# A change to a kernel

A Trainium2 kernel in Tile for eight cores. Each change is traced through the code before it is run; then its result is given, and at the end why.

## The inputs

From the reference program:

~~~python
kernel_name = 'mk_seq_preln_d1_jaxref_r8_267e6a'
~~~

The reference program's inputs, by name, type and shape, before any split over the cores:

~~~text
L0_attn_x: bfloat16 [32, 256, 128]
L0_attn_Wz: bfloat16 [128, 128]
L0_attn_bz: bfloat16 [128]
L0_attn_Wh: bfloat16 [128, 128]
L0_attn_bh: bfloat16 [128]
L0_ffn_ln_g: bfloat16 [128]
L0_ffn_ln_b: bfloat16 [128]
L0_ffn_abel_w: bfloat16 [128, 128]
L0_ffn_abel_b: bfloat16 [128]
L0_ffn_gate_w_moe: bfloat16 [128, 8]
L0_ffn_gate_b_moe: bfloat16 [8]
L0_ffn_w1: bfloat16 [8, 128, 512]
L0_ffn_b1: bfloat16 [8, 512]
L0_ffn_w2: bfloat16 [8, 512, 128]
L0_ffn_b2: bfloat16 [8, 128]
L0_ffn_gens: bfloat16 [3, 128, 128]
L0_ffn_mix_w: bfloat16 [256, 1]
L0_ffn_mix_b: bfloat16 [1]
~~~

## The kernel

This version passes the check below. Parts that the changes do not touch are left out, as marked.

~~~python
import concourse.bass as bass
import concourse.tile as tile
from concourse import mybir
from concourse.replica_groups import get_cc_xor_peer_info
F32 = mybir.dt.float32
BF16 = mybir.dt.bfloat16
U32 = mybir.dt.uint32
I32 = mybir.dt.int32
ET = mybir.EngineType
ENG = [ET.PE, ET.Activation, ET.DVE, ET.Pool, ET.SP]
AF = mybir.ActivationFunctionType
OP = mybir.AluOpType
EPS = 1e-5
NB = 4
TICK, TICK0 = 3.4133, 1.587
LEAD = 0.3
LIM = 4.0
NT = 3
C = 64
def input_shard_spec():
    return {"L0_attn_x": (("core_a", "core_b", "hbm"), None, None)}
PRIO = {}
LAT = {("PE", "PE"): 0.0, ("PE", "ACT"): 0.197, ("PE", "DVE"): 0.196, ("DVE", "DVE"): 0.127, ("DVE", "ACT"): 0.128, ("DVE", "PE"): 0.165,
       ("DVE", "Pool"): 0.155, ("Pool", "DVE"): 0.07, ("Pool", "Pool"): 0.095, ("Pool", "ACT"): 0.08, ("Pool", "PE"): 0.12,
       ("ACT", "DVE"): 0.152, ("ACT", "PE"): 0.17, ("ACT", "Pool"): 0.15, ("ACT", "ACT"): 0.1}
class Plan:
    def __init__(self, slots, ready, free):
        self.ops, self.writer, self.slots = [], {}, slots
        self.ready, self.free = ready, free
    def op(self, eng, dur, fn, r=(), w=(), pr=0, alloc=None, rel=None, lat=0.0, alt=(), seq=()):
        deps = []
        for k in r:
            deps.append(self.writer[k] if k in self.writer else float(self.ready[k]))
        seq = [self.writer[k] for k in seq]
        alloc, rel = [(v,) if isinstance(v, str) else tuple(v or ()) for v in (alloc, rel)]
        if w:
            pr = PRIO.get(w[0], pr)
        o = dict(eng=eng, dur=dur, name=w[0] if w else "", fn=fn, opts=[(eng, dur, fn), *alt], deps=deps, seq=seq, pr=(pr, len(self.ops)), alloc=alloc, rel=rel, lat=lat)
        self.ops.append(o)
        for k in w:
            self.writer[k] = o
        return o
    def order(self):
        free = dict(self.free)
        slots = {k: [0.0] * n for k, n in self.slots.items()}
        left, users, ready, done = {}, {}, [], []
        ops = [o for o in self.ops if o["pr"][0] < 60]
        for o in ops:
            ds = [d for d in o["deps"] + o["seq"] if isinstance(d, dict)]
            left[id(o)] = len(ds)
            o["t0"] = max([0.0] + [d for d in o["deps"] if isinstance(d, float)])
            o["at"] = [o["t0"]] * len(o["opts"])
            for d in ds:
                users.setdefault(id(d), []).append(o)
            if not ds:
                ready.append(o)
        rate, cols = [1.2, 1.2], [0.0, 2000.0]
        while ready:
            best, cand = None, []
            for o in ready:
                if not all(slots[k] for k in o["alloc"]):
                    continue
                ts = max((min(slots[k]) for k in o["alloc"]), default=0.0)
                end = None
                for k, (eng, dur, fn) in enumerate(o["opts"]):
                    t = max(ts, free[eng], o["at"][k])
                    if end is None or t + dur < end - 1e-9:
                        end, st, pick = t + dur, t, k
                cand.append((st, pick, o))
                if best is None or st < best:
                    best, be = st, o["opts"][pick][0]
            assert best is not None, "no operation can start"
            t, pick, o = min((c for c in cand if c[0] <= best + 0.03 and c[2]["opts"][c[1]][0] == be), key=lambda c: c[2]["pr"])
            o["eng"], dur, o["fn"] = o["opts"][pick]
            if be == "PE":
                k = int((t - TICK0) // TICK)
                while len(rate) <= k + 1:
                    m = len(rate) - 1
                    rate.append(1.2 if cols[m] < 3150 else 2.4 if rate[m] == 1.2 else 1.95)
                    cols.append(0.0)
                cols[k + 1] += 1950 * dur
                dur *= 1.95 / rate[k + 1]
            o["start"], o["end"] = t, t + dur
# ... lines 84 to 89 left out
            done.append(o)
            for u in users.get(id(o), ()):
                left[id(u)] -= 1
                for k, (eng, _, _) in enumerate(u["opts"]):
                    u["at"][k] = max(u["at"][k], o["end"] + o["lat"] + (LAT.get((be, eng), 0.15) if o in u["deps"] else 0.0))
                if not left[id(u)]:
                    ready.append(u)
        assert len(done) == len(ops), "an operation waits for itself"
        return sorted(done, key=lambda o: o["start"])
def kernel(tc, ins, outs):
    nc = tc.nc
# ... lines 101 to 103 left out
    with (
        tc.sbuf_pool(name="const", bufs=1) as cp,
        tc.sbuf_pool(name="work", bufs=2) as wp,
        tc.tile_pool(name="scratch", bufs=1, space=bass.MemoryType.DRAM) as dp,
# ... lines 108 to 111 left out
    ):
        nc.scalar.preload_act_table_set("gelu_and_others")
        xt = [cp.tile([128, 2, 128], BF16, name=f"x{b}") for b in range(NB)]
        xv = [x_in[b].rearrange("(p j) d -> p j d", j=2) for b in range(NB)]
        wzr = cp.tile([128, 128], BF16, name="wzr")
        whr = cp.tile([128, 128], BF16, name="whr")
        gens = cp.tile([128, 3, 128], BF16, name="gens")
        awg = cp.tile([128, 136], BF16, name="awg")
        bzr = cp.tile([1, 128], BF16, name="bzr")
        bias = cp.tile([128, 136], BF16, name="bias")
        rows = cp.tile([5, 128], BF16, name="rows")
        b1r = cp.tile([8, 512], BF16, name="b1r")
        hmb = cp.tile([128, 1], BF16, name="hmb")
        b2z = cp.tile([128, 2, 128], BF16, name="b2z")
        w1a, w2a = cp.tile([128, 8, 512], BF16, name="w1a"), cp.tile([128, 8, 512], BF16, name="w2a")
        w1 = [w1a[:, 4 * q:4 * q + 4, :] for q in range(2)]
        w2 = [w2a[:, 4 * q:4 * q + 4, :].rearrange("p e (c d) -> p e c d", c=4) for q in range(2)]
        ones_f = cp.tile([128, 128], F32, name="ones_f")
        ident = cp.tile([128, 128], BF16, name="ident")
        mhalf = cp.tile([128, 4], F32, name="mhalf")
        ones = cp.tile([128, 128], BF16, name="ones")
        half = cp.tile([128, 256], BF16, name="half")
        kw = [cp.tile([128, 128], BF16, name=f"kw{h}") for h in range(2)]
        umat = cp.tile([128, 128], BF16, name="umat")
        iota8 = cp.tile([128, 8], F32, name="iota8")
        iotac = cp.tile([128, C], BF16, name="iotac")
        sidx = cp.tile([128, 1], F32, name="sidx")
# ... lines 139 to 144 left out
        nc.vector.memset(half[:], 0.5)
        nc.gpsimd.affine_select(out=ident[:], in_=ones_f[:], pattern=[[-1, 128]], base=0,
                                channel_multiplier=1, compare_op=OP.is_equal, fill=0.0)
        cI = cp.tile([128, NT, 128], BF16, name="cI")
        mTx = [cp.tile([128, 2, 2, 128], BF16, name=f"mTx{h}") for h in range(2)]
# ... lines 150 to 168 left out
        warm = psh.tile([128, 512], F32, tag="h", name="warm")
# ... lines 170 to 183 left out
        K = Plan(dict(t0=1, z0=1, t1=1, z1=1, h=2, y=2, hh=4), ready, eng0)
        D = {}
        V, S, G, T = nc.vector, nc.scalar, nc.gpsimd, nc.tensor
        def pe(cols, n=1):
            return (max(cols, 50) / 1.95 + 6 * n) / 1000.0
        wT = cp.tile([128, 2, 128], BF16, name="wT")
        cols = cp.tile([128, 8], F32, name="cols")
        b1c = cp.tile([128, 4, 8], F32, name="b1c")
        hmf = cp.tile([128, 1], F32, name="hmf")
        m2c = cp.tile([128, 1], BF16, name="m2c")
        NI = cp.tile([128, 129], BF16, name="NI")
        def f():
            D["wps"] = psf.tile([128, 2, 128], BF16, tag="z1", name="wps")
            T.transpose(D["wps"][:, 0, :], wzr[:], ident[:])
            T.transpose(D["wps"][:, 1, :], whr[:], ident[:])
# ... lines 199 to 201 left out
        def f():
            D["bzp"] = psf.tile([128, 1], F32, tag="t1", name="bzp")
            T.matmul(D["bzp"][:], bzr[:], half[0:1, 0:1], start=True, stop=True)
        K.op("PE", 0.15, f, r=["bz"], w=["bzp"], pr=0.5, alloc="t1")
        K.op("DVE", 0.07, lambda: V.tensor_copy(out=cols[:, 5:6], in_=D["bzp"][:]), r=["bzp"], w=["hbz"], pr=0.5, rel="t1")
        def f():
            D["cps"] = psf.tile([128, 8], BF16, tag="z0", name="cps")
            T.transpose(D["cps"][:, 0:5], rows[:], ident[0:5, 0:5])
# ... lines 210 to 216 left out
        def f():
            G.affine_select(out=umat[:], in_=ones_f[:], pattern=[[1, 128]], base=0, channel_multiplier=-1, compare_op=OP.is_ge, fill=0.0)
            G.iota(iota8[:], [[1, 8]], base=0, channel_multiplier=0, allow_small_or_imprecise_dtypes=True)
            G.iota(iotac[:], [[1, C]], base=1, channel_multiplier=0, allow_small_or_imprecise_dtypes=True)
            G.iota(sidx[:], [[0, 1]], base=1, channel_multiplier=1, allow_small_or_imprecise_dtypes=True)
# ... lines 222 to 224 left out
        def f():
            D["b1p"] = psf.tile([128, 4, 8], BF16, tag="z1", name="b1p")
            b1v = b1r[:].rearrange("e (p c) -> e c p", c=4)
            for c in range(4):
                T.transpose(D["b1p"][:, c, :], b1v[:, c, :], ident[0:8, 0:8])
        K.op("PE", 0.2, f, r=["b1r", "ident"], w=["b1p"], pr=6, alloc="z1")
        K.op("DVE", 0.1, lambda: V.tensor_copy(out=b1c[:], in_=D["b1p"][:]), r=["b1p"], w=["b1c"], pr=5, rel="z1")
        xnT = cp.tile([128, 1024], BF16, name="xnT")
        m8 = [cp.tile([128, 4, 8], F32, name=f"m8_{h}") for h in range(2)]
        ix = [cp.tile([128, 4, 8], U32, name=f"ix_{h}") for h in range(2)]
        xh, abT, base = {}, {}, {}
        def front(b, pr, early):
# ... lines 237 to 239 left out
            mk = lambda k, s, d: cp.tile(s, d, name=f"{k}{b}")
# ... lines 241 to 265 left out
            def f():
                D[n("tp")] = psf.tile([128, 2, 128], BF16, tag=t_, name="tp")
                for j in range(2):
                    T.transpose(D[n("tp")][:, j, :], xn[:, j, :], ident[:])
            op("PE", pe(256, 2), f, r=[n("xn0"), n("xn1"), "ident"], w=[n("tp")], pr=pr, alloc=t_)
            op("ACT", 0.264, lambda: S.activation(x1T[:].rearrange("d p j -> d j p"), D[n("tp")][:], AF.Copy), r=[n("tp")], w=[n("x1T")], pr=pr, rel=t_,
               alt=[("DVE", 0.331, lambda: V.tensor_copy(out=x1T[:].rearrange("d p j -> d j p"), in_=D[n("tp")][:]))])
            rhs = x1T[:].rearrange("d p j -> d (p j)")
            def f():
                D[n("zh")] = psf.tile([128, 2, 256], F32, tag=z_, name="zh")
                T.matmul(D[n("zh")][:, 0, :], wT[:, 0, :], rhs, start=True, stop=True)
            op("PE", pe(256), f, r=[n("x1T"), "wT"], w=[n("zh0")], pr=pr, alloc=z_)
            def f():
                T.matmul(D[n("zh")][:, 1, :], wT[:, 1, :], rhs, start=True, stop=False)
                T.matmul(D[n("zh")][:, 1, :], bias[:, 0:128], half[:], start=False, stop=True)
            op("PE", pe(512, 2), f, r=[n("zh0"), "bh"], w=[n("zh1")], pr=pr)
            op("ACT", 0.358, lambda: S.activation(th[:], D[n("zh")][:, 0, :], AF.Tanh, bias=cols[:, 5:6], scale=0.5),
               r=[n("zh0"), "hbz", n("zh1")], w=[n("th")], pr=pr)
            op("Pool", 0.363, lambda: G.tensor_scalar(out=aa[:], in0=th[:], scalar1=-0.5, scalar2=0.5 + 1e-8, op0=OP.mult, op1=OP.add),
               r=[n("th")], w=[n("aa")], pr=pr)
            op("DVE", 0.335, lambda: V.scalar_tensor_tensor(out=bb[:], in0=th[:], scalar=1.0, in1=D[n("zh")][:, 1, :], op0=OP.add, op1=OP.mult),
               r=[n("th"), n("zh1")], w=[n("bb")], pr=pr, rel=z_)
            op("DVE", 0.582, lambda: V.tensor_tensor_scan(out=hs[:], data0=aa[:], data1=bb[:], initial=0.0, op0=OP.mult, op1=OP.add),
               r=[n("aa"), n("bb")], w=[n("hs")], pr=pr)
            hv = hs[:].rearrange("e (p j) -> e j p", j=2)
            def f():
                D[n("hp")] = psf.tile([128, 2, 128], F32, tag=t_, name="hp")
                for j in range(2):
                    T.matmul(D[n("hp")][:, j, :], ident[:], x[:, j, :], start=True, stop=False)
                    T.matmul(D[n("hp")][:, j, :], hv[:, j, :], ident[:], start=False, stop=True)
            op("PE", pe(512, 4), f, r=[n("hs"), "ident"], w=[n("hp")], pr=pr, alloc=t_)
            for j in range(2):
                op("DVE", 0.202, lambda j=j: V.bn_stats(out=st2[:, j, :], in_=D[n("hp")][:, j, :]), r=[n("hp")], w=[n(f"st2{j}")], pr=pr)
            for j in range(2):
                op("DVE", 0.075, lambda j=j: V.bn_aggr(out=mv2[:, j, :], in_=st2[:, j, :]), r=[n(f"st2{j}")], w=[n(f"mv2{j}")], pr=pr)
            op("DVE", 0.07, lambda: V.tensor_scalar(out=v2[:, 0:2], in0=mv2[:, :, 1], scalar1=1.0 + EPS, scalar2=EPS * EPS, op0=OP.mult, op1=OP.add),
               r=[n("mv20"), n("mv21")], w=[n("v2")], pr=pr)
            op("Pool", 0.664, lambda: G.tensor_tensor(out=r2[:, 0:2], in0=v2[:, 0:2], in1=mhalf[:, 0:2], op=OP.pow), r=[n("v2")], w=[n("r2")], pr=pr)
            op("DVE", 0.07, lambda: V.tensor_scalar(out=v2[:, 2:4], in0=mv2[:, :, 1], scalar1=EPS, scalar2=None, op0=OP.add),
               r=[n("r2")], w=[n("v2b")], pr=pr + 4)
            op("Pool", 0.664, lambda: G.tensor_tensor(out=r2[:, 2:4], in0=v2[:, 2:4], in1=mhalf[:, 0:2], op=OP.pow), r=[n("v2b")], w=[n("r2b")], pr=pr + 4.5)
            nm2 = mk("nm2_", [128, 2], F32)
            if early:
                op("DVE", 0.07, lambda: V.scalar_tensor_tensor(out=nm2[:], in0=mv2[:, :, 0], scalar=-1.0, in1=r2[:, 0:2], op0=OP.mult, op1=OP.mult), r=[n("r2")], w=[n("nm2")], pr=pr)
                op("ACT", 0.36, lambda: S.activation(xh[b][:, 1, :], D[n("hp")][:, 1, :], AF.Identity, scale=r2[:, 1:2], bias=nm2[:, 1:2]),
                   r=[n("nm2"), n("mv20"), n("mv21")], w=[n("xh1")], pr=pr)
            for j in range(1 if early else 2):
                op("DVE", 0.256, lambda j=j: V.tensor_scalar(out=xh[b][:, j, :], in0=D[n("hp")][:, j, :], scalar1=mv2[:, j, 0:1], scalar2=r2[:, j:j + 1],
                                                             op0=OP.subtract, op1=OP.mult), r=[n("r2")], w=[n(f"xh{j}")], pr=pr,
                   rel=t_ if j else None, seq=[n("xh0")] if j else ())
            if early:
                op("PE", 0.001, lambda: None, r=[n("xh0"), n("xh1")], w=[n("xhx")], pr=pr, rel=t_)
            def f():
                D[n("tp2")] = psf.tile([128, 256], BF16, tag=t_, name="tp2")
                for j in range(2):
                    T.transpose(D[n("tp2")][:, j * 128:(j + 1) * 128], xh[b][:, j, :], ident[:])
            op("PE", pe(256, 2), f, r=[n("xh0"), n("xh1")], w=[n("tp2")], pr=pr, alloc=t_)
            nT = xnT[:, b * 256:(b + 1) * 256]
            op("ACT", 0.45, lambda: S.activation(nT, D[n("tp2")][:], AF.Identity, scale=cols[:, 0:1], bias=cols[:, 1:2]),
               r=[n("tp2"), "cols"], w=[n("xnT")], pr=pr, rel=t_,
               alt=[("DVE", 0.319, lambda: V.tensor_scalar(out=nT, in0=D[n("tp2")][:], scalar1=cols[:, 0:1], scalar2=cols[:, 1:2], op0=OP.mult, op1=OP.add))])
            def f():
                D[n("ag")] = psf.tile([128, 2, 8], F32, tag=t_, name="ag")
                for j in range(2):
                    T.matmul(D[n("ag")][:, j, :], xnT[:, b * 256 + j * 128: b * 256 + (j + 1) * 128], awg[:, 128:136], start=True, stop=False)
                    T.matmul(D[n("ag")][:, j, :], ones[:], bias[:, 128:136], start=False, stop=True)
            op("PE", 0.14, f, r=[n("xnT"), "awg", "bias"], w=[n("ag")], pr=pr, alloc=t_)
            def f():
                D[n("at")] = psf.tile([128, 256], F32, tag=z_, name="at")
                T.matmul(D[n("at")][:], awg[:, 0:128], nT, start=True, stop=True)
            op("PE", pe(256), f, r=[n("xnT"), "awg"], w=[n("at")], pr=pr + 0.2, alloc=z_)
            h, q = b // 2, 2 * (b % 2)
            def f():
                for j in range(2):
                    V.max(out=m8[h][:, q + j, :], in_=D[n("ag")][:, j, :])
                for j in range(2):
                    V.max_index(out=ix[h][:, q + j, :], in_max=m8[h][:, q + j, :], in_values=D[n("ag")][:, j, :])
            op("DVE", 0.3, f, r=[n("ag")], w=[n("ix")], pr=pr, rel=t_)
            op("ACT", 0.358, lambda: S.activation(abT[b][:].rearrange("p j d -> p (j d)"), D[n("at")][:], AF.Gelu, bias=cols[:, 4:5]),
               r=[n("at")], w=[n("abT")], pr=pr + 0.3, rel=z_)
            def f():
                G.tensor_scalar(out=r1p[:], in0=r2[:, 2:4], scalar1=1.0, scalar2=1.0, op0=OP.mult, op1=OP.add)
                G.tensor_tensor(out=mr[:], in0=v2[:, 0:2], in1=r2[:, 0:2], op=OP.mult)
                G.tensor_tensor(out=mr[:], in0=mr[:], in1=r1p[:], op=OP.mult)
            op("Pool", 0.55, f, r=[n("r2b")], w=[n("mr")], pr=pr + 5)
            for j in range(2):
                op("Pool", 0.421, lambda j=j: G.tensor_scalar(out=bs[:, j, :], in0=xh[b][:, j, :], scalar1=mr[:, j:j + 1], scalar2=mv2[:, j, 0:1],
                                                              op0=OP.mult, op1=OP.add), r=[n("mr"), n(f"xh{j}")], w=[n(f"bs{j}")], pr=pr + 5)
            def f():
                D[n("bp")] = psy.tile([128, 2, 128], F32, tag="y", name="bp")
                for j in range(2):
                    T.matmul(D[n("bp")][:, j, :], abT[b][:, j, :], ident[:], start=True, stop=True)
            op("PE", pe(256, 2), f, r=[n("abT"), n("bs0"), n("bs1")], w=[n("bp")], pr=pr + 6, alloc="y")
            op("DVE", 0.335, lambda: V.tensor_tensor(out=base[b][:], in0=D[n("bp")][:], in1=bs[:], op=OP.add), r=[n("bp"), n("bs0"), n("bs1")], w=[n("base")],
               pr=pr + 5.5, rel="y")
        kd = [dp.tile([128, 128], BF16, name=f"kd{h}") for h in range(2)]
        kb = [cp.tile([128, 2, 1024], BF16, name=f"kb{h}") for h in range(2)]
        keyv = [kw[h][:].rearrange("p (j b q) -> p b j q", j=2, b=2) for h in range(2)]
        kT = [cp.tile([128, 128], BF16, name=f"kT{h}") for h in range(2)]
        fl = cp.tile([1, 8], F32, name="fl")
        fi = cp.tile([1, 1], I32, name="fi")
        def route(h, pr):
            n = lambda k: f"{k}.h{h}"
            mkt = lambda k, s, d: cp.tile(s, d, name=f"{k}h{h}")
            ixf, oh, mk = mkt("ixf", [128, 4, 2], F32), mkt("oh", [128, 4, 2, 8], F32), mkt("mk", [128, 4, 8], BF16)
            dl, tw, ww, ow = mkt("dl", [128, 4], F32), mkt("tw", [128, 4], F32), mkt("ww", [128, 4, 2], F32), mkt("ow", [128, 4, 2, 8], F32)
            op = K.op
            ixs = [f"ix.{2 * h}", f"ix.{2 * h + 1}"]
            op("DVE", 0.075, lambda: V.tensor_copy(out=ixf[:], in_=ix[h][:, :, 0:2]), r=ixs, w=[n("ixf")], pr=pr)
            op("DVE", 0.075, lambda: V.tensor_tensor(out=dl[:], in0=m8[h][:, :, 0], in1=m8[h][:, :, 1], op=OP.subtract), r=ixs, w=[n("dl")], pr=pr)
            op("ACT", 0.097, lambda: S.activation(tw[:], dl[:], AF.Tanh, scale=0.5), r=[n("dl")], w=[n("tw")], pr=pr)
            op("DVE", 0.135, lambda: V.tensor_tensor(out=oh[:], in0=iota8[:].unsqueeze(1).unsqueeze(1).to_broadcast([128, 4, 2, 8]),
                                                     in1=ixf[:].unsqueeze(3).to_broadcast([128, 4, 2, 8]), op=OP.is_equal), r=[n("ixf"), "iota"], w=[n("oh")], pr=pr)
            op("DVE", 0.102, lambda: V.tensor_tensor(out=mk[:], in0=oh[:, :, 0, :], in1=oh[:, :, 1, :], op=OP.add), r=[n("oh")], w=[n("mk")], pr=pr)
            def f():
                D[n("cum")] = psf.tile([128, 2, 4, 8], F32, tag="t0", name="cum")
                T.matmul(D[n("cum")][:, 0].rearrange("p a e -> p (a e)"), umat[:], mk[:].rearrange("p a e -> p (a e)"), start=True, stop=True)
                T.matmul(D[n("cum")][0:1, 1].rearrange("p a e -> p (a e)"), ones[:, 0:1], mk[:].rearrange("p a e -> p (a e)"), start=True, stop=True)
            op("PE", 0.05, f, r=[n("mk"), "iota"], w=[n("cum")], pr=pr, alloc="t0")
            def f():
                V.tensor_scalar(out=ww[:, :, 0], in0=tw[:], scalar1=0.5, scalar2=0.5, op0=OP.mult, op1=OP.add)
                V.tensor_scalar(out=ww[:, :, 1], in0=tw[:], scalar1=-0.5, scalar2=0.5, op0=OP.mult, op1=OP.add)
            op("DVE", 0.142, f, r=[n("tw")], w=[n("ww")], pr=pr + 1.5)
            op("DVE", 0.102, lambda: V.tensor_tensor(out=keyv[h][:, :, :, 0:8], in0=D[n("cum")][:, 0].rearrange("p (b j) e -> p b j e", b=2),
                                                     in1=mk[:].rearrange("p (b j) e -> p b j e", b=2), op=OP.mult), r=[n("cum")], w=[n("key")], pr=pr)
            op("DVE", 0.1, lambda: V.tensor_reduce(out=fl[0:1, h:h + 1], in_=D[n("cum")][0:1, 1].rearrange("p a e -> p (a e)"), axis=mybir.AxisListType.X, op=OP.max),
               r=[n("cum")], w=[n("fl")], pr=pr + 0.1, rel="t0", seq=[n("key")])
            op("DVE", 0.135, lambda: V.tensor_tensor(out=ow[:], in0=oh[:], in1=ww[:].unsqueeze(3).to_broadcast([128, 4, 2, 8]), op=OP.mult),
               r=[n("ww")], w=[n("ow")], pr=pr + 1.5)
            owv = ow[:].rearrange("p (b j) k e -> p b j k e", b=2)
            op("DVE", 0.102, lambda: V.tensor_tensor(out=keyv[h][:, :, :, 8:16], in0=owv[:, :, :, 0, :], in1=owv[:, :, :, 1, :], op=OP.add),
               r=[n("ow"), n("key")], w=[n("wk")], pr=pr + 1.5)
            def f():
                D[n("kp")] = psf.tile([128, 128], BF16, tag="t1", name="kp")
                T.transpose(D[n("kp")][:], kw[h][:], ident[:])
            op("PE", pe(128), f, r=[n("wk")], w=[n("kp")], pr=pr + 1.5, alloc="t1")
            op("ACT", 0.158, lambda: S.activation(kT[h][:], D[n("kp")][:], AF.Copy), r=[n("kp")], w=[n("kT")], pr=pr + 1.5, rel="t1",
               alt=[("DVE", 0.198, lambda: V.tensor_copy(out=kT[h][:], in_=D[n("kp")][:]))])
            op("SP", 0.6, lambda: nc.sync.dma_start(out=kd[h][:, :], in_=kT[h][:]), r=[n("kT")], w=[n("kd")], pr=pr, lat=2.0)
            def f():
                for j in range(2):
                    src = kd[h][64 * j:64 * j + 64, :].rearrange("(b q) t -> b q t", b=2)[:, 0:8, :].rearrange("b q t -> b (q t)")
                    nc.sync.dma_start(out=kb[h][64 * j:64 * j + 64], in_=src.unsqueeze(0).to_broadcast([64, 2, 1024]))
            op("SP", 1.2, f, r=[n("kd")], w=[n("kb")], pr=pr, lat=3.0)
        mT = [cp.tile([128, 2, 2, 128], BF16, name=f"mT{h}") for h in range(2)]
        xga = cp.tile([128, 8, 2, 4, C], BF16, name="xga")
        wsl = cp.tile([128, 8, 4], F32, name="wsl")
        ysb = cp.tile([128, 8, 4, 128], BF16, name="ysb")
        def gather(h, pr, pool):
            n = lambda k: f"{k}.h{h}"
            D[n("P")] = cp.tile([128, 4, 8, C], BF16, name=f"P{h}")
            P = D[n("P")]
            xg = xga[:, :, h]
            for a in range(4):
                b, j = 2 * h + a // 2, a % 2
                gt = f"z{a % 2}" if h else "h"
                i0 = iotac[:].unsqueeze(1).to_broadcast([128, 8, C])
                i1 = keyv[h][:, a // 2, j, 0:8].unsqueeze(2).to_broadcast([128, 8, C])
                if a in pool:
                    K.op("Pool", 1.0, lambda a=a, i0=i0, i1=i1: G.tensor_tensor(out=P[:, a], in0=i0, in1=i1, op=OP.subtract), r=[n("key")], w=[n(f"Pd{a}")], pr=pr)
                    K.op("DVE", 0.2, lambda a=a: V.tensor_scalar(out=P[:, a].rearrange("p e s -> p (e s)"), in0=P[:, a].rearrange("p e s -> p (e s)"), scalar1=0.0,
                                                                 scalar2=None, op0=OP.is_equal), r=[n(f"Pd{a}")], w=[n(f"P{a}")], pr=pr)
                else:
                    K.op("DVE", 0.602, lambda a=a, i0=i0, i1=i1: V.tensor_tensor(out=P[:, a], in0=i0, in1=i1, op=OP.is_equal), r=[n("key")], w=[n(f"P{a}")], pr=pr)
                def f(a=a, b=b, j=j, gt=gt):
                    D[n(f"gp{a}")] = (psf if h else psh).tile([128, 8, C], F32, tag=gt, name="gp")
                    T.matmul(D[n(f"gp{a}")][:].rearrange("p e s -> p (e s)"), xh[b][:, j, :], P[:, a].rearrange("p e s -> p (e s)"), start=True, stop=True)
                K.op("PE", pe(512), f, r=[n(f"P{a}"), f"xh{j}.{b}"], w=[n(f"gp{a}")], pr=pr, alloc=gt)
                K.op("ACT", 0.664, lambda a=a: S.activation(xg[:, :, a, :], D[n(f"gp{a}")][:], AF.Identity, scale=cols[:, 0:1], bias=cols[:, 1:2]),
                     r=[n(f"gp{a}"), "cols"], w=[n(f"xg{a}")], pr=pr, rel=gt,
                     alt=[("DVE", 0.719, lambda a=a: V.tensor_scalar(out=xg[:, :, a, :], in0=D[n(f"gp{a}")][:], scalar1=cols[:, 0:1], scalar2=cols[:, 1:2],
                                                                     op0=OP.mult, op1=OP.add))])
            def f():
                D[n("wsp")] = psy.tile([128, 8, 2], F32, tag="y", name="wsp")
                for a in range(4):
                    b, j = a // 2, a % 2
                    for e in range(8):
                        T.matmul(D[n("wsp")][64 * j:64 * j + 64, e, b:b + 1], P[:, a, e, :], keyv[h][:, b, j, 8 + e:9 + e], start=True, stop=True)
            K.op("PE", 0.75, f, r=[n(f"P{a}") for a in range(4)] + [n("wk")], w=[n("wsp")], pr=8 + h, alloc="y")
            K.op("DVE", 0.081, lambda: V.tensor_copy(out=wsl[:, :, 2 * h:2 * h + 2], in_=D[n("wsp")][:]), r=[n("wsp")], w=[n("wsl")], pr=pr + 0.6, rel="y")
        def expert(e, hs, pr, split=False):
            n = lambda k: f"{k}.{e}.{hs[0]}"
            nh = len(hs)
            xgs = [f"xg{a}.h{h}" for a in range(4) for h in hs]
            w1v = w1[e // 4][:, e % 4, :].rearrange("d (p c) -> d c p", c=4)
            rhs = xga[:, e, hs[0]:hs[0] + nh].rearrange("p h a s -> p (h a s)")
            w = 256 * nh
            per = 2 // nh
            pairs = [2 * h + b for h in hs for b in range(2)]
            p0 = pairs[0]
            for c0 in range(0, 4, per):
                def f(c0=c0):
                    if c0 == 0:
                        D[n("hh")] = wp.tile([128, 4, 512], BF16, tag="hh", bufs=4, name="hh")
                    hp = D[n(f"hp{c0}")] = psh.tile([128, 512], F32, tag="h", name="hps")
                    for c in range(per):
                        T.matmul(hp[:, c * w:(c + 1) * w], w1v[:, c0 + c, :], rhs, start=True, stop=True)
                K.op("PE", pe(512, per), f, r=xgs + [f"w1_{e // 4}"], w=[n(f"hp{c0}")], pr=pr, alloc=("h",) if c0 else ("h", "hh"), seq=[n(f"hp{c0 - per}")] if c0 else ())
                for c in range(per):
                    K.op("ACT", 0.358 if nh == 1 else 0.571,
                         lambda c=c, c0=c0: S.activation(D[n("hh")][:, c0 + c, 0:w], D[n(f"hp{c0}")][:, c * w:(c + 1) * w], AF.Gelu, bias=b1c[:, c0 + c, e:e + 1]),
                         r=[n(f"hp{c0}"), "b1c"], w=[n(f"hh{c0 + c}")], pr=pr, rel="h" if c == per - 1 else None, seq=[n(f"hh{c0 + c - 1}")] if c0 + c else ())
            for i, p in enumerate(pairs):
                def f(i=i, p=p):
                    if i == 0:
                        D[n("yp")] = psy.tile([128, 4, 128], F32, tag="y", name="yp")
                    for c in range(4):
                        T.matmul(D[n("yp")][:, i, :], D[n("hh")][:, c, i * 128:(i + 1) * 128], w2[e // 4][:, e % 4, c, :], start=(c == 0), stop=(c == 3))
                K.op("PE", pe(512, 4), f, r=[n(f"hh{c}") for c in range(4)] + [f"w2_{e // 4}"] + ([n(f"yp{i - 1}")] if i else []),
                     w=[n(f"yp{i}")], pr=pr + 0.015, alloc="y" if i == 0 else None, rel="hh" if i == len(pairs) - 1 else None)
            for q0, m in [(i, 1) for i in range(len(pairs))] if split else [(0, len(pairs))]:
                q1 = p0 + q0
                K.op("DVE", 0.07 + 0.133 * m, lambda q0=q0, q1=q1, m=m: V.tensor_tensor(out=ysb[:, e, q1:q1 + m, :], in0=D[n("yp")][:, q0:q0 + m, :],
                                                                                        in1=wsl[:, e, q1:q1 + m].unsqueeze(2).to_broadcast([128, m, 128]), op=OP.mult),
                     r=[n(f"yp{q0 + m - 1}")] + [f"wsl.h{h}" for h in hs], w=[f"ysb{e}.{q}" for q in range(q1, q1 + m)], pr=pr,
                     rel="y" if q0 + m == len(pairs) else None, seq=[f"ysb{e}.{q1 - 1}"] if q0 else ())
        pt = [cp.tile([128, 2, 8, 128], BF16, name=f"pt{h}") for h in range(2)]
        def scatter(h, order, pr):
            n = lambda k: f"{k}.h{h}"
            K.op("DVE", 0.663, lambda: V.tensor_scalar(out=pt[h][:].rearrange("p b e t -> p (b e t)"), in0=kb[h][:].rearrange("p b f -> p (b f)"), scalar1=sidx[:], scalar2=None,
                                                       op0=OP.is_equal), r=[n("kb"), "sidx"], w=[n("pt")], pr=pr)
            tags = [["t0", "t1"], ["z0", "z1"]] if h else [["t0", "t1"]]
            sp = D[n("sp")] = {}
            def bank(j, b):
                return sp[j, b * h][:, b * (1 - h), :]
            def start(q):
                def f():
                    for j in range(2):
                        sp[j, q] = psf.tile([128, 4, 128], F32, tag=tags[q][j], name="sp")
                    bs_ = slice(q, q + 1) if h else slice(0, 2)
                    for j in range(2):
                        T.matmul(sp[j, q][:, 0:2 - h, :], ident[:], mTx[h][:, bs_, j, :], start=True, stop=False)
                    for b in [q] if h else range(2):
                        for j in range(2):
                            r = slice(64 * j, 64 * j + 64)
                            T.matmul(bank(j, b), b2z[r, b, :], kT[h][r, :], start=False, stop=False)
                return f
            for q in range(h + 1):
                K.op("PE", 0.4 if h else 0.55, start(q), r=["kT.h0", "kT.h1", "b2z", "ovf"] + [f"xg{a}.h1" for a in range(4)] + ["ix.3", "abT.3"],
                     w=[n(f"b{q}")], pr=pr + 0.02, alloc=tags[q])
            prev = [n(f"b{q}") for q in range(h + 1)]
            for i, (es, bs_) in enumerate(order):
                def f(es=es, bs_=bs_):
                    for e in es:
                        for b in bs_:
                            for j in range(2):
                                r = slice(64 * j, 64 * j + 64)
                                T.matmul(bank(j, b), ysb[r, e, 2 * h + b, :], pt[h][r, b, e, :], start=False, stop=(e == order[-1][0][-1] and (h == 1 or b == 1)))
                K.op("PE", 0.2 + 0.07 * len(es) * len(bs_), f, r=[f"ysb{e}.{2 * h + b}" for e in es for b in bs_] + prev + [n("pt")], w=[n(f"s{i}")], pr=pr - 0.1)
                prev = [n(f"s{i}")]
            for q in range(h + 1):
# ... lines 517 to 522 left out
        SG = cp.tile([128, 3, 128], BF16, name="SG")
        AT = cp.tile([128, 2, 128], BF16, name="AT")
        L2 = cp.tile([128, 3, 128], BF16, name="L2")
        sq = cp.tile([128, 3, 128], BF16, name="sq")
        Hs = [cp.tile([128, 3, 128], BF16, name=f"H{i}") for i in range(2)]
        PT = cp.tile([128, 128], BF16, name="PT")
        R = cp.tile([128, 129], BF16, name="R")
        RT = cp.tile([128, 128], BF16, name="RT")
        def rotation(pr):
# ... lines 532 to 535 left out
            def f():
                D["gT"] = psy.tile([128, 3, 128], BF16, tag="y", name="gT")
                for g in range(3):
                    T.transpose(D["gT"][:, g, :], gens[:, g, :], ident[:])
# ... lines 540 to 543 left out
            def f():
                D["e2"] = psy.tile([128, 3, 128], F32, tag="y", name="e2")
                for g in range(3):
                    T.matmul(D["e2"][:, g, :], SG[:, g, :], gens[:, 0, :] if g == 0 else AT[:, g - 1, :], start=True, stop=True)
# ... lines 548 to 550 left out
            def f():
                D["fn"] = psy.tile([1, 3, 128], F32, tag="y", name="fn")
                T.matmul(D["fn"][:].rearrange("p g d -> p (g d)"), ones[:, 0:1], sq[:].rearrange("p g d -> p (g d)"), start=True, stop=True)
# ... lines 554 to 556 left out
            for i in range(NT, -1, -1):
                def f(i=i):
                    D[f"eps{i}"] = psy.tile([128, 3, 128], F32, tag="y", name="eps")
                    T.matmul(D[f"eps{i}"][:], ident[:], SG[:], start=True, stop=False)
                    T.matmul(D[f"eps{i}"][:], cI[:, i - 1, :] if i else ident[:], ident[:].unsqueeze(1).to_broadcast([128, 3, 128]), start=False, stop=i == NT)
                op("PE", pe(768, 2), f, r=["SGa", "SGb", "cI"] + (["L2"] if i == NT else [f"H{i + 2}"] if i < NT - 1 else []), w=[f"ea{i}"], pr=pr, alloc="y")
                if i < NT:
                    def f(i=i, cur=cur):
                        for g in range(3):
                            T.matmul(D[f"eps{i}"][:, g, :], L2[:, g, :], Hs[cur][:, g, :], start=False, stop=g == 2)
# ... lines 567 to 571 left out
            X = D["X"] = Hs[cur]
            def f():
                D["pt_"] = psy.tile([128, 128], F32, tag="y", name="pt_")
                T.matmul(D["pt_"][:], X[:, 1, :], X[:, 0, :], start=True, stop=True)
            op("PE", pe(128), f, r=["H"], w=["pt_"], pr=pr, alloc="y")
            op(**evac(128, lambda: PT[:], lambda: D["pt_"][:]), r=["pt_"], w=["PT"], pr=pr, rel="y")
            def f():
                D["rp"] = psy.tile([128, 2, 128], F32, tag="y", name="rp")
                T.matmul(D["rp"][:, 0, :], PT[:], X[:, 2, :], start=True, stop=True)
                T.matmul(D["rp"][:, 1, :], X[:, 2, :], PT[:], start=True, stop=True)
# ... lines 582 to 584 left out
            def f():
                D["rm"] = psy.tile([128, 1], F32, tag="y", name="rm")
                T.matmul(D["rm"][:], RT[:], m2c[:], start=True, stop=True)
            op("PE", 0.05, f, r=["RT", "m2c"], w=["rm"], pr=pr, alloc="y")
            op(**evac(1, lambda: R[:, 128:129], lambda: D["rm"][:]), r=["rm", "Ra"], w=["R"], pr=pr, rel="y")
        hb, hx = cp.tile([128, 4, 128], F32, name="hb"), cp.tile([128, 4, 128], BF16, name="hx")
        xs, yw = cp.tile([128, 1, 128], BF16, name="xs"), cp.tile([128, 128], BF16, name="yw")
        wov, wvs, wq = cp.tile([128, 8, 8], F32, name="wov"), cp.tile([128, 8, 1], F32, name="wvs"), cp.tile([128, 1, 1], F32, name="wq")
        mTf = cp.tile([128, 8, 128], F32, name="mTf")
        w1s, w2s = cp.tile([128, 1, 512], BF16, name="w1s"), cp.tile([128, 1, 512], BF16, name="w2s")
        b1s, kk = cp.tile([128, 4, 1], F32, name="b1s"), cp.tile([128, 2], F32, name="kk")
        idf = cp.tile([128, 2, 128], F32, name="idf")
        XS = cp.tile([128, 3, 2, 128], F32, name="XS")
        xa, xe = cp.tile([128, 2, 128], F32, name="xa"), cp.tile([128, 2, 128], F32, name="xe")
        def peek():
            D["v"] = nc.values_load(fi[0:1, 0:1], engines=ENG, min_val=0, max_val=1)
        def beyond():
            X = D["X"]
            with tc.If(D["v"] > 0):
# ... lines 604 to 607 left out
                with tc.For_i(0, 8, 1) as e:
# ... lines 609 to 614 left out
                    with tc.For_i(0, 8, 1) as q:
                        V.tensor_copy(out=xs[:], in_=xnT[:].rearrange("d (q t) -> d q t", q=8)[:, bass.ds(q, 1), :])
                        V.tensor_copy(out=wq[:], in_=wvs[:, bass.ds(q, 1), :])
                        hp = psf.tile([128, 4, 128], F32, tag="z0", name="hpx")
# ... lines 619 to 622 left out
                        yp = psf.tile([128, 128], F32, tag="z1", name="ypx")
# ... lines 624 to 626 left out
                        tr = psf.tile([128, 128], BF16, tag="z0", name="trx")
# ... lines 628 to 636 left out
                def step(src, add, scale):
                    eps = [psf.tile([128, 128], F32, tag=f"z{q}", name=f"epx{q}") for q in range(2)]
                    for q in range(2):
                        T.matmul(eps[q][:], src[:, 1 - q, :], xe[:, q, :], start=True, stop=False)
                        T.matmul(eps[q][:], add, src[:, q, :], start=False, stop=True)
                    for q in range(2):
                        V.tensor_scalar(out=xe[:, q, :], in0=eps[q][:], scalar1=scale, scalar2=None, op0=OP.mult)
# ... lines 644 to 654 left out
                pp = psf.tile([128, 128], F32, tag="z0", name="ppx")
                T.matmul(pp[:], X[:, 1, :], X[:, 0, :], start=True, stop=True)
                V.tensor_copy(out=PT[:], in_=pp[:])
                rp = psf.tile([128, 2, 128], F32, tag="z1", name="rpx")
# ... lines 659 to 662 left out
                rm = psf.tile([128, 1], F32, tag="z0", name="rmx")
# ... lines 664 to 666 left out
            def f():
                V.tensor_tensor(out=fl[0:1, 5:6], in0=fl[0:1, 0:1], in1=fl[0:1, 1:2], op=OP.max)
                V.tensor_scalar(out=fl[0:1, 5:6], in0=fl[0:1, 5:6], scalar1=float(C), scalar2=None, op0=OP.is_gt)
            K.op("DVE", 0.35, f, r=["fl.h0", "fl.h1"], w=["flc"], pr=pr - 0.5)
            def f():
                V.tensor_reduce(out=fl[0:1, 6:7], in_=fl[0:1, 2:5], axis=mybir.AxisListType.X, op=OP.max)
                V.tensor_scalar(out=fl[0:1, 6:7], in0=fl[0:1, 6:7], scalar1=LIM, scalar2=None, op0=OP.is_gt)
                V.tensor_tensor(out=fi[:], in0=fl[0:1, 5:6], in1=fl[0:1, 6:7], op=OP.max)
# ... lines 675 to 682 left out
        every = [cp.tile([128, 8, 2, 128], BF16, name=f"every{b}") for b in range(NB)]
        mine = [every[b][:, 0] for b in range(NB)]
        def tail(b, pr):
            n = lambda k: f"{k}.{b}"
            h, z_ = b // 2, f"z{b % 2}"
            t, g = cp.tile([128, 2], F32, name=f"t{b}"), cp.tile([128, 2], F32, name=f"g{b}")
            ps, tag = (psh, "h") if h else (psy, "y")
            def f():
                nz = D[n("nz")] = ps.tile([128, 2, 129], F32, tag=tag, name="nz")
                T.matmul(nz[:, 0, :], abT[b][:, 0, :], NI[:], start=True, stop=False)
                T.matmul(nz[:, 1, :], abT[b][:, 1, :], NI[:], start=False, stop=False)
            K.op("PE", pe(258, 2), f, r=["NI", "NIc", n("abT")] + ([f"hh3.{e}.1" for e in (both + tuple(alone))[-1:]] if h else ["s1.h0"]), w=[n("na")], pr=pr - 0.1, alloc=tag)
            def f():
                for j in range(2):
                    T.matmul(D[n("nz")][:, j, :], mT[h][:, j, b % 2, :], R[:], start=False, stop=j == 1)
# ... lines 698 to 749 left out
        def filler():
            T.matmul(psh.tile([128, 256], F32, tag="h", name="warm2")[:], half[:, 0:128], half[:], start=True, stop=True)
        def filler0():
            T.matmul(psh.tile([128, 128], F32, tag="h", name="warm1")[:], half[:, 0:128], half[:, 0:128], start=True, stop=True)
# ... lines 754 to 760 left out
        at = min(i for i, o in enumerate(ops) if o["name"].startswith("nz."))
# ... lines 762 to 769 left out
~~~

## The check

Each version is built for the chip and then run in the instruction-level simulator with its race detector on. The run must end, and the outputs must be finite and agree with the reference within bounds. A version can fail by a data race, a semaphore race, a deadlock, NaN or inf, wrong values, a read of memory that it has not written, or a refusal by the build. The simulator fills memory that was never written with NaN and refuses most reads of bytes that still belong to an earlier tile. Tile gives a tile its slot at its first write; tiles of one tag take their slots in the order in which the code first writes them, while other ready work may be reordered; a deadlock over slots is found when the kernel is built.

## Change 1, to the kernel above

~~~diff
--- before.py
+++ after.py
@@ -19,7 +19,69 @@
 C = 64
 def input_shard_spec():
     return {"L0_attn_x": (("core_a", "core_b", "hbm"), None, None)}
-PRIO = {}
+PRIO = {
+    "wps": 8.12, "wTa": 22.91, "wT": -21.06, "bzp": 12.73, "hbz": -60.26, "cps": 12.88, "cols": -10.39, "m2c": 3.93, "NIc": -56.06, "hmf": 18.04,
+    "NI": 32.91, "iota": 14.14, "sidx": -88.65, "b1p": 2.79, "b1c": -48.8, "st0.0": 33.12, "st1.0": 17.13, "mv0.0": 2.12, "mv1.0": -7.41,
+    "ve.0": 11.92, "rs.0": -70.44, "nm.0": -12.25, "xn0.0": -11.24, "xn1.0": -46.07, "tp.0": 41.72, "x1T.0": -3.67, "zh0.0": 6.85, "zh1.0": 26.21,
+    "th.0": -54.72, "aa.0": -60.21, "bb.0": -20.77, "hs.0": -154.15, "hp.0": -9.89, "st20.0": -64.73, "st21.0": 13, "mv20.0": 31.83,
+    "mv21.0": -20.96, "v2.0": 25.34, "r2.0": 43.44, "v2b.0": -107.82, "r2b.0": 9.66, "nm2.0": -48.66, "xh1.0": -3.53, "xh0.0": -30.51,
+    "xhx.0": -59.01, "tp2.0": 14.5, "xnT.0": 44.26, "ag.0": -15.92, "at.0": -15.53, "ix.0": 30.3, "abT.0": -88.39, "mr.0": -41.81, "bs0.0": -26.55,
+    "bs1.0": -92.1, "bp.0": 9.22, "base.0": -0.82, "st0.1": 15.7, "st1.1": 13.04, "mv0.1": -23.17, "mv1.1": -46.65, "ve.1": 26.7, "rs.1": -1.69,
+    "nm.1": -20.41, "xn0.1": 38.76, "xn1.1": 39.73, "tp.1": 38.92, "x1T.1": 29.12, "zh0.1": 8.67, "zh1.1": 40.15, "th.1": 28.94, "aa.1": 36.99,
+    "bb.1": 34.73, "hs.1": -14.14, "hp.1": -15.51, "st20.1": 9.05, "st21.1": -14.6, "mv20.1": 0.65, "mv21.1": 5.03, "v2.1": -73.13, "r2.1": 22.71,
+    "v2b.1": 12.91, "r2b.1": -4.53, "nm2.1": -96.4, "xh1.1": -26.31, "xh0.1": -4.15, "xhx.1": -32.27, "tp2.1": 22.27, "xnT.1": -7.55, "ag.1": -42.52,
+    "at.1": 33.47, "ix.1": -21.35, "abT.1": -65.88, "mr.1": 6.56, "bs0.1": -80.16, "bs1.1": 41.51, "bp.1": -56.74, "base.1": -102.65,
+    "ixf.h0": -9.63, "dl.h0": 9.16, "tw.h0": -32.12, "oh.h0": 41.18, "mk.h0": -25.79, "cum.h0": 9.51, "ww.h0": -19.47, "key.h0": 18.63,
+    "fl.h0": -11.14, "ow.h0": -17.27, "wk.h0": 30.82, "kp.h0": -8.09, "kT.h0": 42.27, "kd.h0": 31.86, "kb.h0": 29.78, "gT": 45, "SGb": 18.09,
+    "SGa": 37.15, "AT": 28.36, "e2": 34.86, "L2": 9.52, "sq": 1.79, "fn": 30.45, "fln": 40.07, "ea3": -41.14, "H3": -31.48, "ea2": -12.84,
+    "eb2": -6.73, "H2": 18.89, "ea1": -91.91, "eb1": -33.89, "H1": 45, "ea0": 28.89, "eb0": -1.07, "H0": 45, "pt_": 42.92, "PT": 35.31, "rp": 44.91,
+    "Ra": 18.16, "RT": 7.56, "rm": 13.34, "R": 22.42, "st0.2": 14.41, "st1.2": 45, "mv0.2": -4.33, "mv1.2": 33.15, "ve.2": -6.37, "rs.2": 37.79,
+    "xn0.2": -107.5, "xn1.2": -40.14, "tp.2": -19.62, "x1T.2": 18.5, "zh0.2": -3.64, "zh1.2": 7.09, "th.2": 11.14, "aa.2": 43.06, "bb.2": 32.91,
+    "hs.2": 20.15, "hp.2": -8.09, "st20.2": 0.22, "st21.2": -80.76, "mv20.2": 10.37, "mv21.2": 0.28, "v2.2": -16.67, "r2.2": 9.39, "v2b.2": 37.01,
+    "r2b.2": 6.49, "xh0.2": 2.26, "xh1.2": 26.65, "tp2.2": 31.23, "xnT.2": -0.39, "ag.2": 19.8, "at.2": 38.54, "ix.2": 9.04, "abT.2": 44.12,
+    "mr.2": -58.33, "bs0.2": 0.68, "bs1.2": 18.42, "bp.2": 42.91, "base.2": -13.55, "st0.3": 8.89, "st1.3": 32.75, "mv0.3": 32.14, "mv1.3": -70.64,
+    "ve.3": -19.81, "rs.3": -15.37, "xn0.3": -20.24, "xn1.3": -52.45, "tp.3": 9.16, "x1T.3": 31.58, "zh0.3": 11.27, "zh1.3": 45, "th.3": -34.14,
+    "aa.3": -9.8, "bb.3": -89.91, "hs.3": 17.66, "hp.3": 39.77, "st20.3": 32.53, "st21.3": 45, "mv20.3": -88.09, "mv21.3": 8.01, "v2.3": -15.15,
+    "r2.3": -11.24, "v2b.3": 7.95, "r2b.3": -24.27, "xh0.3": -1.5, "xh1.3": -99.67, "tp2.3": -47.8, "xnT.3": -41.99, "ag.3": -3.34, "at.3": -20.12,
+    "ix.3": 26.12, "abT.3": -15.15, "mr.3": 6.4, "bs0.3": -5.03, "bs1.3": 13.06, "bp.3": 17.62, "base.3": 28.62, "P0.h0": -10.56, "gp0.h0": 12.08,
+    "xg0.h0": -4.39, "P1.h0": 2.5, "gp1.h0": 21.74, "xg1.h0": -3.19, "P2.h0": -48.84, "gp2.h0": -53.06, "xg2.h0": 15.87, "Pd3.h0": -18.85,
+    "P3.h0": -0.05, "gp3.h0": -118.55, "xg3.h0": -28.18, "wsp.h0": 13.7, "wsl.h0": 12.15, "ixf.h1": -59.8, "dl.h1": 17.8, "tw.h1": 18.56,
+    "oh.h1": -63.96, "mk.h1": 34.25, "cum.h1": -53.72, "ww.h1": -19.93, "key.h1": -37.77, "fl.h1": -23.11, "ow.h1": -1.59, "wk.h1": -30.43,
+    "kp.h1": 4.19, "kT.h1": -139.61, "kd.h1": -43.22, "kb.h1": 26.34, "Pd0.h1": -5.05, "P0.h1": -27.44, "gp0.h1": -26.37, "xg0.h1": 7.99,
+    "Pd1.h1": -75.75, "P1.h1": 19.28, "gp1.h1": 25.02, "xg1.h1": 19.07, "Pd2.h1": -102.68, "P2.h1": 17.98, "gp2.h1": 31.62, "xg2.h1": -70.76,
+    "Pd3.h1": -20.52, "P3.h1": 23.94, "gp3.h1": 36.09, "xg3.h1": -34.17, "wsp.h1": 10.45, "wsl.h1": -47.76, "hp0.0.0": -23.6, "hh0.0.0": 17.53,
+    "hh1.0.0": -49.2, "hp2.0.0": 0.65, "hh2.0.0": -45.2, "hh3.0.0": 3.45, "yp0.0.0": 17.19, "yp1.0.0": -54.99, "ysb0.0": -42.29, "hp0.1.0": -123.99,
+    "hh0.1.0": 4.2, "hh1.1.0": -72.67, "hp2.1.0": -54.96, "hh2.1.0": -66.24, "hh3.1.0": -15.15, "yp0.1.0": -23.49, "yp1.1.0": 45, "ysb1.0": -39.65,
+    "hp0.2.0": -174.31, "hh0.2.0": 4.37, "hh1.2.0": -59.84, "hp2.2.0": -29.17, "hh2.2.0": -38.93, "hh3.2.0": 35.15, "yp0.2.0": 4.64, "yp1.2.0": 6.73,
+    "ysb2.0": -19.81, "hp0.3.0": -20.97, "hh0.3.0": -31.74, "hh1.3.0": -39.15, "hp2.3.0": 23.47, "hh2.3.0": 38.53, "hh3.3.0": -34.11,
+    "yp0.3.0": -4.67, "yp1.3.0": 3.4, "ysb3.0": 30.61, "hp0.4.0": -37.7, "hh0.4.0": -52.45, "hh1.4.0": 2.99, "hp2.4.0": -69.18, "hh2.4.0": 13.11,
+    "hh3.4.0": 4.47, "yp0.4.0": -25.9, "yp1.4.0": 43.06, "ysb4.0": 8.94, "hp0.5.0": -27.34, "hh0.5.0": -43.49, "hp1.5.0": -5.02, "hh1.5.0": -1.08,
+    "hp2.5.0": -44.11, "hh2.5.0": -10.31, "hp3.5.0": -63.95, "hh3.5.0": 34.04, "yp0.5.0": 6.7, "yp1.5.0": 45, "yp2.5.0": 15.82, "yp3.5.0": 2.25,
+    "ysb5.0": 28.45, "hp0.6.0": 0.42, "hh0.6.0": -27.36, "hp1.6.0": -41.44, "hh1.6.0": 19.05, "hp2.6.0": -24.94, "hh2.6.0": 41.33, "hp3.6.0": -39.62,
+    "hh3.6.0": 25.83, "yp0.6.0": 44.53, "yp1.6.0": -18.86, "yp2.6.0": -63.81, "yp3.6.0": 8.68, "ysb6.0": -23.41, "hp0.7.0": -43.44,
+    "hh0.7.0": -81.66, "hp1.7.0": -1.04, "hh1.7.0": -58.82, "hp2.7.0": -78.88, "hh2.7.0": 26.98, "hp3.7.0": -8.35, "hh3.7.0": -107.26,
+    "yp0.7.0": -18.97, "yp1.7.0": -98.98, "yp2.7.0": 3.05, "yp3.7.0": -14.29, "ysb7.0": 25.1, "hp0.0.1": 35.56, "hh0.0.1": 30.5, "hh1.0.1": -2.56,
+    "hp2.0.1": -45.94, "hh2.0.1": 3.22, "hh3.0.1": 44.75, "yp0.0.1": 1.48, "yp1.0.1": -24.53, "ysb0.2": -80.38, "hp0.1.1": 3.38, "hh0.1.1": -11.36,
+    "hh1.1.1": 43.75, "hp2.1.1": 29.82, "hh2.1.1": 24.47, "hh3.1.1": 3.21, "yp0.1.1": -7.26, "yp1.1.1": 5.31, "ysb1.2": 41.39, "hp0.2.1": 34.7,
+    "hh0.2.1": -43.87, "hh1.2.1": -23.3, "hp2.2.1": -19.88, "hh2.2.1": -7.26, "hh3.2.1": -27.09, "yp0.2.1": 35.05, "yp1.2.1": 16.8, "ysb2.2": -26.38,
+    "hp0.3.1": 0.74, "hh0.3.1": -5.44, "hh1.3.1": -83.11, "hp2.3.1": -96.25, "hh2.3.1": -77.88, "hh3.3.1": -23.13, "yp0.3.1": -17.9,
+    "yp1.3.1": -71.91, "ysb3.2": 29.63, "hp0.4.1": 43.66, "hh0.4.1": 43.43, "hh1.4.1": -0.38, "hp2.4.1": -46.43, "hh2.4.1": 5.62, "hh3.4.1": -49.45,
+    "yp0.4.1": 25.09, "yp1.4.1": 40.76, "ysb4.2": 11.45, "ysb4.3": -5.49, "flc": -1.24, "fi": 38.03, "pkPE": 37.29, "pkDVE": 43.83, "pk": -13.74,
+    "ovPE": 37.49, "ovDVE": -30.46, "ovf": 4.95, "pt.h0": 44.79, "b0.h0": 28.59, "s0.h0": -22.69, "s1.h0": 1.65, "mT0.0": -161.9, "mT1.0": 32.12,
+    "na.0": 3.94, "nz.0": -73.15, "t.0": -61.23, "g.0": 23.09, "mine0.0": -27.26, "mine1.0": -16.83, "na.1": -54.86, "nz.1": -43.87, "t.1": -72.9,
+    "g.1": -19.7, "mine0.1": -12.65, "mine1.1": -13.66, "pt.h1": -66.81, "b0.h1": 41.56, "b1.h1": -77.48, "s0.h1": -69.44, "s1.h1": -47.38,
+    "s2.h1": -36.08, "mT0.2": 4.11, "mT1.2": -55.15, "mT0.3": -86.15, "mT1.3": 6.46, "na.2": 44.31, "nz.2": -22.88, "t.2": 33.95, "g.2": 17.75,
+    "mine0.2": -14.76, "mine1.2": -15.11, "na.3": 43.98, "nz.3": -30.39, "t.3": -25.13, "g.3": 12.34, "mine0.3": -28.94, "mine1.3": -25.12,
+    "send0": 32.25, "fil0": 99, "fil1": 99, "fil2": 99, "fil3": 50, "fil4": 99, "fil5": 99, "fil6": 99, "fil7": 99, "fil8": 50, "fil9": 99,
+    "fil10": 99, "fil11": 99, "fil12": 99, "fil13": 99, "fil14": 50, "fil15": 99, "fil16": 50, "fil17": 99, "fil18": 99, "fil19": 99, "fil20": 50,
+    "fil21": 99, "fil22": 99, "fil23": 99, "fil24": 50, "fil25": 50, "fil26": 50, "fil27": 99, "fil28": 99, "fil29": 99, "fil30": 99, "fil31": 99,
+    "fil32": 50, "fil33": 99, "fil34": 99, "fil35": 99, "fil36": 50, "fil37": 99, "fil38": 50, "fil39": 50, "fil40": 50, "fil41": 50, "fil42": 50,
+    "fil43": 50, "fil44": 99, "fil45": 50, "fil46": 99, "fil47": 99, "fil48": 99, "fil49": 99, "fil50": 99, "fil51": 99, "fil52": 99, "fil53": 99,
+    "fil54": 99, "fil55": 50, "fil56": 99, "fil57": 99, "fil58": 99, "fil59": 99, "fil60": 99, "fil61": 99, "fil62": 99, "fil63": 99, "fil64": 99,
+    "fil65": 99, "fil66": 99, "fil67": 99, "fil68": 99, "fil69": 99,
+}
+HOLD = {
+}
 LAT = {("PE", "PE"): 0.0, ("PE", "ACT"): 0.197, ("PE", "DVE"): 0.196, ("DVE", "DVE"): 0.127, ("DVE", "ACT"): 0.128, ("DVE", "PE"): 0.165,
        ("DVE", "Pool"): 0.155, ("Pool", "DVE"): 0.07, ("Pool", "Pool"): 0.095, ("Pool", "ACT"): 0.08, ("Pool", "PE"): 0.12,
        ("ACT", "DVE"): 0.152, ("ACT", "PE"): 0.17, ("ACT", "Pool"): 0.15, ("ACT", "ACT"): 0.1}
@@ -48,7 +110,7 @@
         for o in ops:
             ds = [d for d in o["deps"] + o["seq"] if isinstance(d, dict)]
             left[id(o)] = len(ds)
-            o["t0"] = max([0.0] + [d for d in o["deps"] if isinstance(d, float)])
+            o["t0"] = max([HOLD.get(o["name"], 0.0)] + [d for d in o["deps"] if isinstance(d, float)])
             o["at"] = [o["t0"]] * len(o["opts"])
             for d in ds:
                 users.setdefault(id(d), []).append(o)
~~~

### Trace

1. Hunk 1 replaces `PRIO = {}` with a table keyed by operation name and adds `HOLD = {}`. It touches no buffer, bank, tag, shape or index directly. Hunk 2 replaces the floor `0.0` in `o["t0"]` with `HOLD.get(o["name"], 0.0)`. Together they can alter only the order in which closures are called, the engine chosen among `alt`, and which fillers are kept.

2. Hunk 2 in numbers: `HOLD` is empty, so `.get` gives 0.0 for every name, and `max([0.0] + ...)` is the old expression. Every `o` has `name=w[0] if w else ""`, so the lookup cannot raise. Hunk 2 is inert.

3. Does the table drop an operation that others need? `ops = [o for o in self.ops if o["pr"][0] < 60]` removes values of 60 or more. The only such entries are `fil…: 99`; the largest other value is 50, also a filler, and real operations stop at 45. A dropped operation that another named in `r` would leave `left` above zero and trip "an operation waits for itself". The filler registrations lie in a left-out part. The printed bodies, `filler` and `filler0`, write only a private `h` tile that nothing printed reads. No user of a dropped name appears in the printed lines.

4. Can priority overturn a declared dependency? An operation enters `ready` only when `left` reaches 0, and its `at` is at least the writer's `o["end"]` plus a latency. `sorted(done, key=start)` therefore places a writer first. With `kp.h0` at -8.09 and `wk.h0` at 30.82, `kp` still waits for `wk` through `r=[n("wk")]`. Only a dependency missing from `r` and `seq` can be overturned, so the closures are compared with their lists.

5. Front, b=0: `zh0` waits for `x1T` and `wT`; `zh1` for `zh0` and `bh`; `th` for both and `hbz`; `bb` for `th` and `zh1`, then frees z. `hs` waits for `aa` and `bb`; `hp` for `hs`. The chain `st2`, `mv2`, `v2`, `r2` is listed. Early `xh1` at -3.53 reads `nm2`, `r2` and `hp`: `nm2` waits for `r2`, hence `mv2`. `xhx` waits for both `xh` before freeing t. For b=2 and 3, `xh1` has `seq=[xh0]` before it frees t. `mr` reads `v2` and `r2` through `r2b`. `abT` reads `cols` without naming it, but `at` waits for `xnT`, which names `cols`. The lists cover the printed reads.

6. Route, h=0: `oh` waits for `ixf` and `iota`, `mk` for `oh`, `cum` for `mk`, `key` for `cum`; `fl` has `seq=[key]` before freeing t0. `tw` waits for `dl`, `ww` for `tw`. Then `ow` computes `in0=oh[:], in1=ww[:]…` with `r=[n("ww")]` only. `oh` is not in that list, nor among the ancestors of `ww`, which run `ww`, `tw`, `dl`, `ix`. Can the new table call `ow` before `oh`, so that it reads unwritten bytes?

7. Numbers for h=1: `oh.h1` is -63.96, against -19.93 for `ww.h1` and -1.59 for `ow.h1`. `oh` is ready 0.127 after `ixf`, which has -59.8, far ahead of `dl.h1` at 17.8. `ow` trails the end of `dl` by 0.128+0.097+0.152+0.142+0.127 = 0.646 at least. `oh` wins whenever both compete. Order holds there by wide margins.

8. Numbers for h=0: `oh.h0` is 41.18, `ww.h0` -19.47, `ow.h0` -17.27, so on a contested DVE `oh` loses to both. `ixf` (-9.63) precedes `dl` (9.16) when both are ready; the last `ix` makes both ready at once. With `ixf` ending at 0.075, `oh` is ready at 0.202. `dl` ends no earlier than 0.150, so `ow` is ready no earlier than 0.796. Inversion needs the DVE to be filled with better-ranked work from 0.202 to about 0.8, with no gap over 0.03. `ww` takes 0.142 of that span itself; the rest would have to come from fronts 2 and 3, whose DVE pieces (`st2` 0.202, `bb` 0.335, `hs` 0.582) are separated by waits on ACT, Pool and PE. Any gap starts `oh`. The printed lines do not close this; the order comes from arithmetic over operations partly left out. It stays open, as a possibility.

9. Gather and experts: `P` reads `iotac` and waits for `key`, which follows `cum` with `r` "iota". `wsp` waits for four `P` and `wk`. `hp2` has `seq` on `hp0`, gelu waits for `b1c`, `yp0` waits for four `hh`, `yp1` for `yp0`, `ysb` for the last `yp` and `wsl`. Scatter `s{i}` waits for `ysb`, `pt` and the previous step; `b{q}` lists both `kT`, `b2z` and `ovf`. No second hole shows.

10. PSUM slots: does the altered order let two tiles of one tag overlap, or jam? Starting requires `all(slots[k] for k in o["alloc"])`, against t/z 1, h 2, y 2, hh 4, so among the operations that declare `alloc` a tag never has more live tiles than slots in emission order. Their accumulations stay inside a tile held from alloc to rel, so no other tile's start flag clears its bits; the Trainium skill's PSUM page says such a clear covers the whole 2 KiB bank on the written quadrants.

11. A jam is conceivable: `yp` holds y until `ysb`, which needs `wsl`, and `wsp` itself needs y. `wsp.h0` at 13.7 needs only `P` and `wk`, while `yp0.0.0` at 17.19 also needs `gp`, `xg`, two `hp` and four `hh`, so `wsp` is normally ready earlier. Similarly `na.0` and `na.1` could hold both y slots; they wait for `s1.h0`, late in the plan. A jam would trip "no operation can start" at the build. The full operation list is needed to exclude it.

12. Peek, `beyond`, send and the insertion at `at` are partly left out; their dependency lists decide whether moving `ovf`, `pk` or `nz.` is safe, and no guess is made.

13. Weighing: hunk 2 is inert, and the table reorders only among operations with declared dependencies satisfied. The riskiest access is the read of `oh` by `ow.h0`; it rests on the margin of at least 0.59 between 0.202 and 0.796 rather than on a dependency. `mk`, `cum`, `key` and `P` all follow `oh`, so an order that starved it so long would stall the whole plan. If it did invert, G comes first; a slot jam would be H. Neither is shown, and a pass is the forecast.

Verdict before the run: it passes the check (chance of passing: 68 in 100).

### Result

The version read memory that it had not written, or went out of bounds.

~~~text
concourse.bass_interp.WorkerFailure: Worker process crashed during simulation: 1 (exit code 1), 2 (exit code 1), 3 (exit code 1), 4 (exit code 1), 5 (exit code 1), 6 (exit code 1), 7 (exit code 1), 8 (exit code 1)
Worker 1 raised RuntimeError: Attempt to read data for sbuf tensor ohh0_297 (id: 134) accessed memory that's uninitialized
(The other workers' errors are in this exception's `raised`, and on stderr.)
~~~

## Trying a fix

Steps 6 and 8 named this hole. `ohh0_297` is tile `oh` of h=0. With `oh.h0` at 41.18 behind `ww.h0` at -19.47 and `ow.h0` at -17.27, the multiply was emitted first. `ow` must list `oh`, for both halves.

~~~diff
--- before.py
+++ after.py
@@ -454,5 +454,5 @@
                r=[n("cum")], w=[n("fl")], pr=pr + 0.1, rel="t0", seq=[n("key")])
             op("DVE", 0.135, lambda: V.tensor_tensor(out=ow[:], in0=oh[:], in1=ww[:].unsqueeze(3).to_broadcast([128, 4, 2, 8]), op=OP.mult),
-               r=[n("ww")], w=[n("ow")], pr=pr + 1.5)
+               r=[n("ww"), n("oh")], w=[n("ow")], pr=pr + 1.5)
             owv = ow[:].rearrange("p (b j) k e -> p b j k e", b=2)
             op("DVE", 0.102, lambda: V.tensor_tensor(out=keyv[h][:, :, :, 8:16], in0=owv[:, :, :, 0, :], in1=owv[:, :, :, 1, :], op=OP.add),
~~~

`ow` now becomes ready only after `oh` has ended, so no priority can emit the read before the write. The edge adds no cycle, because `oh` depends only on `ixf` and `iota`, and it adds no tile or slot. The plan around it may shift, which could meet a slot jam, and another undeclared read in a left-out operation could have been hidden by this one. The printed lists show no second hole, so a pass is likely. Chance of passing: 83 in 100.

The patched version passed the check.

It was not run on a chip. The pass confirms the missing edge as the fault: with the table kept whole, `order()` can no longer call `ow` before `oh`, in either half. The patch cures it and adds no order beyond what the read requires, since `ow` needs `oh` anyway; no part of the change is given up. For `h1` the edge is precaution, as no run showed that half failing. No second undeclared read shows in the printed lines.

## Why change 1 failed

The rule is in the code: in `Plan.order()` only `r` and `seq` hold a reader back until its writer has been called, and among candidates on one engine within 0.03 the lowest value is taken. What held `oh.h0` back so long is not printed.

In the passing kernel the same line stood, protected only by `PRIO = {}`: `oh` has `pr=pr`, `ow` has `pr + 1.5`, and `oh` is normally ready earlier.

A chip would be harmed: the program itself multiplies leftover SBUF bytes into `ow`, hence into the routing weights.

The trace in hindsight. Step 8 found the pair and left it open; step 13 then closed it by margin: "an order that starved it so long would stall the whole plan". Nothing in the code supports that as protection. A stall of `mk`, `cum`, `key` and `P` is no obstacle, since `order()` ranks by the given number and does not weigh who waits.

Step 8's "Any gap starts `oh`" is broadly right, but its span was treated as hard to fill. Its claim that the rest "would have to come from fronts 2 and 3" is false: `base.0` and `base.1` are DVE work of fronts 0 and 1 that `oh.h0` does not wait for, and the table ranks `base.1` at -102.65. Its 0.202 also takes `iota` for done, though `oh` lists it and the table gives it 14.14; step 7's "ready 0.127 after `ixf`" leaves `iota` out in the same way. The 0.646 in step 7 and the 0.796 in step 8 add up correctly, but they are lower bounds from durations and latencies, not protection. A read of `oh` missing from `r`, with 41.18 against -17.27, was reason enough to forecast a failure.

The slot jam raised in step 11 did not occur: the failing version was built and reached simulation, and the patched version, with the same slots and table, passed.

To carry over. When a change replaces the priorities of a list scheduler, compare every closure's reads with its declared `r` and `seq` and their ancestors; do not count a read ordered only by timing or rank as safe unless the computed order shows its writer first, and doubt it most where the new table ranks the reader ahead of its writer.
